# A change to a kernel

A Trainium2 kernel in Tile for eight cores. Each change is traced through the code before it is run; then its result is given, and at the end why.

## The inputs

From the reference program:

~~~python
kernel_name = 'mk_adaln_d2_jaxref_r8_0b6299'
~~~

The reference program's inputs, by name, type and shape, before any split over the cores:

~~~text
L0_attn_x: bfloat16 [2, 1024, 256]
L0_attn_Wq: bfloat16 [256, 256]
L0_attn_bq: bfloat16 [256]
L0_attn_Wk: bfloat16 [256, 256]
L0_attn_bk: bfloat16 [256]
L0_attn_Wv: bfloat16 [256, 256]
L0_attn_bv: bfloat16 [256]
L0_attn_Wo: bfloat16 [256, 256]
L0_attn_bo: bfloat16 [256]
L0_ffn_Wg: bfloat16 [256, 8]
L0_ffn_w1: bfloat16 [8, 256, 896]
L0_ffn_w3: bfloat16 [8, 256, 896]
L0_ffn_w2: bfloat16 [8, 896, 256]
L0_c: bfloat16 [2, 256]
L0_wmod: bfloat16 [256, 1536]
L1_attn_Wq: bfloat16 [256, 256]
L1_attn_Wk: bfloat16 [256, 256]
L1_attn_Wv: bfloat16 [256, 256]
L1_attn_Wo: bfloat16 [256, 256]
L1_attn_gamma: bfloat16 [16]
L1_attn_beta: bfloat16 [16]
L1_ffn_gate_w: bfloat16 [4, 16, 256]
L1_ffn_expert_w: bfloat16 [4, 16, 256, 256]
L1_c: bfloat16 [2, 256]
L1_wmod: bfloat16 [256, 1536]
~~~

## The kernel

This version passes the check below. Parts that the changes do not touch are left out, as marked.

~~~python
from contextlib import ExitStack
import numpy as np
from concourse import bass, mybir
from concourse.kernels.custom_comms.mesh import tile_mesh_alltoall_device, tile_mesh_allgather_device
GRP = [list(range(8))]
ALL = ("core_a", "core_b", "hbm")
f32, f16, bf, i32 = mybir.dt.float32, mybir.dt.float16, mybir.dt.bfloat16, mybir.dt.int32
AF = mybir.ActivationFunctionType
OP = mybir.AluOpType
AX = mybir.AxisListType
CAP = 96
SAFE = 70.0
def input_shard_spec():
    hd = (("core_b", "hbm"), None)
    return {
        "L0_attn_x": (None, ALL, None),
        "L0_attn_Wq": hd, "L0_attn_Wk": hd, "L0_attn_Wv": hd,
        "L0_attn_bq": (("core_b", "hbm"),), "L0_attn_bk": (("core_b", "hbm"),),
        "L1_attn_Wq": hd, "L1_attn_Wk": hd, "L1_attn_Wv": hd,
        "L1_ffn_expert_w": (None, ALL, None, None),
    }
def _consts():
# ... lines 23 to 54 left out
    cs = np.tile(np.concatenate([np.repeat(np.cos(fr), 2, 0), np.repeat(np.sin(fr), 2, 0)]), (4, 1))
# ... lines 56 to 58 left out
    c["late"] = [("idb", eye, bf), ("tri", np.triu(np.ones((128, 128))), bf), ("pc", pc, f16), ("rep", rep, bf), ("nrm", nrm, bf), ("blk", blk, f16),
                 ("ut", np.concatenate([np.triu(np.ones((128, 128)), 1), np.ones((128, 128))], 1), f16),
                 ("iota", np.tile(np.arange(CAP)[None] - 2000.0, (128, 1)), f16), ("idf", eye, f32)]
    return c
def kernel(tc, ins, outs):
    nc = tc.nc
    V, A, T, G, S = nc.vector, nc.scalar, nc.tensor, nc.gpsimd, nc.sync
    ET = mybir.EngineType
    with tc.sbuf_pool(name="cp", bufs=1) as cp, tc.sbuf_pool(name="wp", bufs=2) as wp, \
            tc.manual_schedule(engines={ET.PE, ET.Activation, ET.DVE}):
        _body(tc, ins, outs, cp, wp)
def _body(tc, ins, outs, cp, wp):
    nc = tc.nc
    V, A, T, G, S = nc.vector, nc.scalar, nc.tensor, nc.gpsimd, nc.sync
    def sb(shape, dt, name, **kw):
        return cp.tile(shape, dt, name=name, **kw)
    def after(dma, inst):
        tc.add_manual_dep(dma.ins, inst.ins.name, mybir.DependencyInfo(mybir.DependencyClass.Sync, mybir.DependencyReason.DATA), reason="pace the loads")
    cons = {}
    CON = _consts()
    def load_consts(eng, group):
        parts = []
        for n, a, dt in CON[group]:
            parts.append(np.ascontiguousarray(np.asarray(a).astype(mybir.dt.np(dt))).view(np.uint16))
        a = np.ascontiguousarray(np.concatenate(parts, 1))
        t = sb([128, a.shape[1]], bf, "c_" + group, tag="c_" + group)
# ... lines 85 to 96 left out
        A.dma_start(out=c4[:, 0, :, b], in_=ins["L0_c"][b, :].rearrange("(k p) -> p k", p=128))
# ... lines 98 to 102 left out
        G.dma_start(out=c4[:, 1, :, b], in_=ins["L1_c"][b, :].rearrange("(k p) -> p k", p=128))
# ... lines 104 to 108 left out
        G.dma_start(out=bqk[:, i:i + 1], in_=ins["L0_attn_b" + n][:].unsqueeze(1))
# ... lines 110 to 117 left out
    bob = sb([128, 256], bf, "bob")
    S.dma_start(out=bob[:], in_=ins["L0_attn_bo"][:].unsqueeze(0).to_broadcast([128, 256]))
    zrow = sb([1, 512], f16, "zrow")
    V.memset(zrow[:], 0.0)
    onesh = sb([128, 128], f16, "onesh")
    V.memset(onesh[:], 1.0)
    onesf = sb([128, 128], f32, "onesf")
    G.memset(onesf[:], 1.0)
    tiny = sb([128, 2], f32, "tiny")
    V.memset(tiny[:], 1.0)
# ... lines 128 to 135 left out
    def late_loads():
        r = [S.dma_start(out=ewr[:], in_=ins["L1_ffn_expert_w"][:, :, :, :].rearrange("l e (h o) d -> o l e h d", h=2)),
             S.dma_start(out=wmod[:, 1], in_=ins["L1_wmod"][:, :].rearrange("(k p) n -> p k n", p=128)),
             S.dma_start(out=wo[:, 1], in_=ins["L1_attn_Wo"][:, :].rearrange("(k p) n -> p k n", p=128)),
             S.dma_start(out=gwr[:], in_=ins["L1_ffn_gate_w"][:, :, :].rearrange("l e d -> e l d")),
             S.dma_start(out=wgb[:], in_=ins["L0_ffn_Wg"][:, :].rearrange("(k p) n -> p k n", p=128)),
             S.dma_start(out=gbt0[:, 0:1], in_=ins["L1_attn_gamma"][:].unsqueeze(1)),
             S.dma_start(out=gbt0[:, 1:2], in_=ins["L1_attn_beta"][:].unsqueeze(1))]
        for i, n in enumerate("qkv"):
            r.append(S.dma_start(out=qkv[1][:, i], in_=ins["L1_attn_W" + n][:, :]))
        r.append(S.dma_start(out=boc[:], in_=ins["L0_attn_bo"][:].rearrange("(k p) -> p k", p=128)))
        return r
    w1, w3, w2 = [], [], []
    wfull = []
    def alloc_moe(hf):
        t1_ = sb([128, 4, 2, 896], bf, "w1_%d" % hf, tag="s1_%d" % hf)
        t3_ = sb([128, 4, 2, 896], bf, "w3_%d" % hf, tag="s3_%d" % hf)
        t2_ = sb([128, 4, 7, 256], bf, "w2_%d" % hf, tag="s2_%d" % hf)
        wfull.append((t1_, t3_, t2_))
        for i in range(4):
            w1.append(t1_[:, i])
            w3.append(t3_[:, i])
            w2.append(t2_[:, i])
    def load_moe(j):
        e = j // 3
        if j % 12 == 0:
            alloc_moe(j // 12)
        dst, n = ((w3, "w3"), (w2, "w2"), (w1, "w1"))[j % 3]
        return S.dma_start(out=dst[e], in_=ins["L0_ffn_" + n][e, :, :].rearrange("(k p) n -> p k n", p=128))
    def sqrt_preload():
        A.activation(tiny[:, 1:2], tiny[:, 0:1], AF.Sqrt)
    def exp_preload():
        A.activation(tiny[:, 1:2], tiny[:, 0:1], AF.Exp)
    def ln_stats(xt):
        st = wp.tile([128, 2, 6], f32, name="st", tag="st")
        mv = wp.tile([128, 2, 2], f32, name="mv", tag="mv")
        for b in range(2):
            V.bn_stats(st[:, b, :], xt[:, b, :])
        for b in range(2):
            V.bn_aggr(mv[:, b, :], st[:, b, :])
        r = wp.tile([128, 2], f32, name="rs", tag="rs")
        A.activation(r[:], mv[:, :, 1], AF.Sqrt, bias=eps[:])
        return mv, r
    cur = {}
    npool = [0]
    def phase(nbig, nsm):
        if "st" in cur:
            cur["st"].close()
        st = ExitStack()
        npool[0] += 1
        if nbig:
            cur["b"] = st.enter_context(tc.psum_pool(name="pb%d" % npool[0], bufs=nbig))
        cur["s"] = st.enter_context(tc.psum_pool(name="ps%d" % npool[0], bufs=nsm))
        cur["st"] = st
    def big(name):
        return cur["b"].tile([128, 2, 512], f32, name=name, tag="big")
    def sm(name, dt=f32):
        return cur["s"].tile([128, 512 if dt == f32 else 1024], dt, name=name, tag="sm")
    phase(1, 6)
    if True:
        def warm(n, rhs=None):
            for _ in range(n):
                T.matmul(sm("pwarm")[:], lhsT=onesh[:], rhs=WoT[0][:].rearrange("p k o -> p (k o)") if rhs is None else rhs, start=True, stop=True)
# ... lines 199 to 201 left out
        def silu_c(l):
            o = slice(4 * l, 4 * l + 4)
            V.tensor_scalar(e4[:, o], e4[:, o], 1.0, None, OP.add)
            V.reciprocal(e4[:, o], e4[:, o])
            V.tensor_tensor(sT_[:].rearrange("p l k b -> p (l k b)")[:, o], c8[:, o], e4[:, o], OP.mult)
        exp_preload()
        A.activation(e4[:, 0:4], c8[:, 0:4], AF.Exp, scale=-1.0)
        sqrt_preload()
        st = wp.tile([128, 2, 6], f32, name="st", tag="st")
        mv = wp.tile([128, 2, 2], f32, name="mv", tag="mv")
        V.bn_stats(st[:, 0, :], x[:, 0, :])
        V.bn_stats(st[:, 1, :], x[:, 1, :])
        V.bn_aggr(mv[:, 0, :], st[:, 0, :])
        V.bn_aggr(mv[:, 1, :], st[:, 1, :])
        silu_c(0)
        sT = sT_
        r0 = wp.tile([128, 2], f32, name="rs", tag="rs")
        A.activation(r0[:], mv[:, :, 1], AF.Sqrt, bias=eps[:])
        exp_preload()
        A.activation(e4[:, 4:8], c8[:, 4:8], AF.Exp, scale=-1.0)
        xn0 = sb([128, 2, 256], f16, "xn0")
        V.reciprocal(r0[:], r0[:])
        for b in range(2):
            V.tensor_scalar(xn0[:, b, :], x[:, b, :], mv[:, b, 0:1], r0[:, b:b + 1], OP.subtract, OP.mult)
        modT = sb([128, 2, 6, 2, 2], f32, "modT")
        pm_ = {}
        def mod_mm(l, mods):
            pm = sm("pm%d" % l)
            for m in mods:
                for ch in range(2):
                    for k in range(2):
                        T.matmul(pm[:, (m * 2 + ch) * 2:(m * 2 + ch) * 2 + 2], lhsT=wmod[:, l, k, m * 256 + ch * 128:m * 256 + ch * 128 + 128],
                                 rhs=sT[:, l, k, :], start=(k == 0), stop=(k == 1))
            pm_[l, mods[0]] = pm
        def mod_copy(l, mods):
            pm = pm_[l, mods[0]]
            a, b = mods[0], mods[-1] + 1
            V.tensor_copy(modT[:, l, a:b], pm[:, 4 * a:4 * b].rearrange("p (m c b) -> p m c b", c=2, b=2))
        def mod_fin(l, mods):
            if l == 0:
                mod_copy(l, mods)
            for m in mods:
                if m in (1, 4):
                    V.tensor_scalar(modT[:, l, m], modT[:, l, m], 1.0, None, OP.add)
                if m in (2, 5):
                    u = wp.tile([128, 4], f32, name="u", tag="gu")
                    g2 = wp.tile([128, 4], f32, name="g2", tag="gg")
# ... lines 249 to 254 left out
        def bc_diag(l, m):
            d = wp.tile([128, 2, 2, 128], f16, name="dg", tag="dg", bufs=2)
            for b in range(2):
                for ch in range(2):
                    (G if l else V).tensor_scalar(d[:, b, ch, :], cons["idh"], modT[:, l, m, ch, b:b + 1], None, OP.mult)
            dgs[l, m] = d
        def bc_mm(l, m):
            pm = sm("pbc")
            T.matmul(pm[:], lhsT=onesh[:], rhs=dgs[l, m][:].rearrange("p b c f -> p (b c f)"), start=True, stop=True)
            pm_["bc", l, m] = pm
        def bc_fin(l, m, out, eng=None):
            (eng.copy if eng is A else V.tensor_copy)(out[:], pm_["bc", l, m][:].rearrange("p (b d) -> p b d", b=2))
        def send_h(l, xn):
            hs = wp.tile([128, 8, 2, 128], f16, name="hs", tag="hs", bufs=1)
            h1 = wp.tile([128, 2, 2, 128], f16, name="h1", tag="h1", bufs=1)
# ... lines 270 to 273 left out
            for b in range(2):
                for k in range(2):
# ... lines 276 to 278 left out
                    else:
                        A.activation(h1[:, b, k, :], src, AF.Identity, bias=modT[:, l, 0, k, b:b + 1], scale=modT[:, l, 1, k, b:b + 1])
                V.tensor_copy(hs[:, 4 * b:4 * b + 4].rearrange("p r k t -> p r (k t)"),
                              h1[:, b].rearrange("p k t -> p (k t)").unsqueeze(1).to_broadcast([128, 4, 256]))
            hT = wp.tile([128, 8, 2, 128], f16, name="hT", tag="hT", bufs=1)
            tile_mesh_alltoall_device(tc, hT[:].rearrange("p r k t -> p r (k t)"), hs[:].rearrange("p r k t -> p r (k t)"), replica_groups=GRP)
# ... lines 285 to 296 left out
        V.tensor_copy(WT0[:, 0], pw[:, 0, 0:320])
        A.copy(WT0[:, 1], pw[:, 1, 0:320])
        pbias = sm("pbias")
        T.matmul(pbias[:, 0:2], lhsT=sel[0:64, 0:128], rhs=bqk[:], start=True, stop=True)
# ... lines 301 to 307 left out
        def wo_mm(l):
            pt = sm("ptw", bf)
            for k in range(2):
                for oh in range(2):
                    T.transpose(pt[:, k * 256 + oh * 128:k * 256 + oh * 128 + 128], wo[:, l, oh, 128 * k:128 * k + 128], cons["idb"])
            pm_["wo", l] = pt
        def wo_fin(l):
            (A.copy if l == 0 else V.tensor_copy)(WoT[l][:], pm_["wo", l][:, 0:512].rearrange("p (k o) -> p k o", k=2))
        Osb = sb([128, 8, 4, 16], f16, "Osb")
        Oall = sb([128, 8, 64], f16, "Oall")
        iters = []
        def attention(l, QT, KT, Vt, dq, bg):
# ... lines 320 to 322 left out
            def pv(item):
                P, i, qc, hp, q0, Ops = item
                for hh in range(2):
                    h = 2 * hp + hh
                    for j in range(q0 // 128, 4):
                        T.matmul(Ops[:, (j * 4 + h) * 17:(j * 4 + h) * 17 + 17], lhsT=P[:, hh, j * 128 - q0:j * 128 - q0 + 128],
                                 rhs=Vt[:, i, h, :], start=False, stop=(i == [t for t in orders[qc] if t <= 4 * qc + j][-1]), skip_group_check=True)
                if i == orders[qc][-1] and hp == 1:
                    o3 = Ops[:, 0:272].rearrange("p (n c) -> p n c", c=17)
                    rc = wp.tile([128, 16], f32, name="rc", tag="rc")
# ... lines 333 to 337 left out
                    V.tensor_tensor(Osb[:, 4 * qc:4 * qc + 4].rearrange("p j h c -> p (j h) c"), o3[:, :, 0:16],
                                    rc[:].unsqueeze(2).to_broadcast([128, 16, 16]), OP.mult)
            n = 0
            for qc in range(2):
                Ops = sm("Ops")
                T.matmul(Ops[:, 0:272], lhsT=zrow[:, 0:128], rhs=zrow[:, 0:272], start=True, stop=True, skip_group_check=True)
                for i in orders[qc]:
# ... lines 345 to 347 left out
                    for hp in range(2):
                        St = big("St")
                        Sts.append(St)
                        for hh in range(2):
                            h = 2 * hp + hh
# ... lines 353 to 356 left out
                    for hp in range(2):
                        St = Sts[hp]
                        P = wp.tile([128, 2, 512], bf, name="P", tag="P", bufs=4)
                        if l == 0:
                            iters.append(A.activation(P[:, :, 0:w], St[:, :, 0:w], AF.Exp, scale=0.25))
                        elif n in (8, 11, 14):
                            sq = wp.tile([128, 2, 512], bf, name="sq", tag="hs", bufs=1)
                            V.tensor_copy(sq[:], St[:])
                            V.tensor_tensor(P[:], sq[:], sq[:], OP.mult)
                        else:
                            iters.append(A.activation(P[:, :, 0:w], St[:, :, 0:w], AF.Square))
                        if i >= 4 * qc:
                            V.tensor_tensor(P[:, :, 0:128], P[:, :, 0:128], cons["tri"].unsqueeze(1).to_broadcast([128, 2, 128]), OP.mult)
                        pend.append((P, i, qc, hp, q0, Ops))
                        for f in bg.get(n, ()):
                            f()
# ... lines 373 to 378 left out
        def out_proj(l, WoG, res, xo, mid=lambda: None, post=lambda OT: None):
            pts = [sm("pto", f16), sm("pto", f16)]
            for b in range(2):
                for k in range(2):
                    T.transpose(pts[b][:, k * 128:(k + 1) * 128],
                                Oall[:, 4 * b + 2 * k:4 * b + 2 * k + 2, :], cons["idh"])
            mid()
            OT = wp.tile([128, 4, 128], f16, name="OT", tag="OT", bufs=1)
            got[0] = V.tensor_copy(OT[:, 0:2], pts[0][:, 0:256].rearrange("p (n t) -> p n t", n=2))
            A.copy(OT[:, 2:4], pts[1][:, 0:256].rearrange("p (n t) -> p n t", n=2))
            pos_ = [sm("po"), sm("po")]
            for b in range(2):
                for k in range(2):
                    T.matmul(pos_[b][:, 0:256], lhsT=OT[:, 2 * b + k, :], rhs=WoG[:, b, k, :], start=(k == 0), stop=(k == 1))
            post(OT)
            for b in range(2):
                V.tensor_tensor(xo[:, b, :], pos_[b][:, 0:256], res[:, b, :], OP.add)
        rope = cons["rope"]
        QT = sb([128, 1024], f16, "QT", tag="QT")
        KT = sb([128, 1024], f16, "KT", tag="KT")
        def proj_T(hT, WT, c0, c, out):
            for k in range(2):
                T.matmul(out, lhsT=WT[:, k, c0:c0 + 128], rhs=hT[:, 4 * c:4 * c + 4, k, :], start=(k == 0), stop=(k == 1))
        def proj_v(c):
            pv_ = sm("pv0")
            for i in range(4):
                for k in range(2):
                    T.matmul(pv_[:, 64 * i:64 * i + 64], lhsT=hT[:, 4 * c + i, k, :], rhs=WT0[:, k, 256:320], start=(k == 0), stop=(k == 1))
            V.tensor_copy(V0[:, 4 * c:4 * c + 4, :, 0:16], pv_[:, 0:256].rearrange("p (i h c) -> p i h c", i=4, h=4))
        kst = [None, None]
        def softmax_exact():
            wide = sb([128, 1920], bf, "wide", tag="c_rope")
            qh = wp.tile([32, 2, 1024], f16, name="qh", tag="hs", bufs=1)
# ... lines 412 to 414 left out
            V.memset(wide[:, 1024:1920], -1e30)
            V.tensor_scalar(wide[:, 896:1024], pt[:, 0:128], 1.0, 1e30, OP.subtract, OP.mult)
            with tc.For_i(0, 4) as h:
                for w, src in enumerate((QT, KT)):
# ... lines 419 to 422 left out
                with tc.For_i(0, 8) as q:
# ... lines 424 to 428 left out
                    nmx = wp.tile([128, 1], f32, name="nmx", tag="nm8")
                    V.tensor_reduce(nmx[:], s_, axis=AX.X, op=OP.max)
                    V.tensor_scalar(nmx[:], nmx[:], -0.25, None, OP.mult)
                    P = wp.tile([128, 1024], bf, name="Pq", tag="P", bufs=4)
                    A.activation(P[:], s_, AF.Exp, bias=nmx[:], scale=0.25)
                    pt = sm("ptq", bf)
                    for i in range(8):
                        T.transpose(pt[:, 128 * i:128 * i + 128], P[:, 128 * i:128 * i + 128], cons["idb"])
                    PT = wp.tile([128, 8, 128], bf, name="PTq", tag="P", bufs=4)
# ... lines 438 to 441 left out
                    rcq = wp.tile([128, 1], f32, name="rcq", tag="nm8")
                    V.reciprocal(rcq[:], po[:, 16:17])
                    V.tensor_scalar(Osb[:, bass.ds(q, 1), bass.ds(h, 1), :].rearrange("p a b c -> p (a b c)"), po[:, 0:16], rcq[:], None, OP.mult)
        def qk_k(c):
            cs = slice(512 * c, 512 * c + 512)
            pk = sm("pk")
            proj_T(hT, WT0, 128, c, pk[:])
            kst[c] = wp.tile([128, 512], f16, name="kst", tag="kst", bufs=2)
            V.scalar_tensor_tensor(kst[c][:], pk[:], bias[:, 1:2], rope[:, cs], OP.add, OP.mult)
        def qk_q(c):
            cs = slice(512 * c, 512 * c + 512)
            pq = sm("pq")
            proj_T(hT, WT0, 0, c, pq[:])
            V.scalar_tensor_tensor(QT[:, cs], pq[:], bias[:, 0:1], rope[:, cs], OP.add, OP.mult)
        def qk_both_mm(c):
            pb = big("pkq")
            proj_T(hT, WT0, 128, c, pb[:, 0, :])
            proj_T(hT, WT0, 0, c, pb[:, 1, :])
            pm_["qk"] = pb
        def qk_both(c):
            cs = slice(512 * c, 512 * c + 512)
            pb = pm_["qk"]
            kst[c] = wp.tile([128, 512], f16, name="kst", tag="kst", bufs=2)
            V.scalar_tensor_tensor(kst[c][:], pb[:, 0, :], bias[:, 1:2], rope[:, cs], OP.add, OP.mult)
            V.scalar_tensor_tensor(QT[:, cs], pb[:, 1, :], bias[:, 0:1], rope[:, cs], OP.add, OP.mult)
        def qk_b(c, eng):
            cs = slice(512 * c, 512 * c + 512)
            pf = sm("pf")
            T.matmul(pf[:], lhsT=cons["fold"], rhs=kst[c][:], start=True, stop=True)
            if eng is A:
                A.copy(KT[:, cs], pf[:])
            else:
                V.tensor_copy(KT[:, cs], pf[:])
        bc = {k: sb([128, 2, 256], f32, "bc_" + k) for k in ("sb0", "cb0", "gb0", "gb1")}
        ga = {}
        WoG = [sb([128, 2, 2, 256], f16, "WoG%d" % l) for l in range(2)]
        xres = sb([128, 2, 256], f32, "xres")
        def ga_tile(l):
            ga[l] = sb([128, 2, 256], f32, "ga%d" % l, tag="ga")
            return ga[l]
        def wog(l):
            for b in range(2):
                G.tensor_tensor(WoG[l][:, b], WoT[l][:], ga[l][:, b, :].unsqueeze(1).to_broadcast([128, 2, 256]), OP.mult)
        def xres_mm():
            pr = sm("pr")
            for k in range(2):
                T.matmul(pr[:, 0:256], lhsT=bvc[:, k:k + 1].to_broadcast([128, 128]), rhs=WoT[0][:, k, :], start=(k == 0), stop=(k == 1))
            pm_["xr"] = pr
        def xres_fin():
            tb = wp.tile([128, 256], f32, name="tb", tag="tb", bufs=1)
            V.tensor_tensor(tb[:], pm_["xr"][:, 0:256], bob[:], OP.add)
            for b, e in ((0, V), (1, G)):
                e.tensor_tensor(xres[:, b, :], ga[0][:, b, :], tb[:], OP.mult)
                e.tensor_tensor(xres[:, b, :], xres[:, b, :], x[:, b, :], OP.add)
        wsend = [sb([128, 1024], bf, "wsend%d" % l) for l in range(4)]
        EW = []
        def ew_mm(l):
            pt = sm("pte", bf)
            for dh in range(2):
                for e in range(2):
                    for oh in range(2):
                        o = dh * 512 + e * 256 + oh * 128
                        T.transpose(pt[:, o:o + 128], ewr[:, l, e, oh, 128 * dh:128 * dh + 128], cons["idb"])
            pm_["ew", l] = pt
        def ew_fin(l):
            pt = pm_["ew", l]
            A.copy(wsend[l][:], pt[:])
        gwT = sb([128, 4, 2, 32], f16, "gwT")
        def gw_mm():
            pt = sm("ptg", bf)
            for l in range(4):
                for k in range(2):
                    o = (l * 2 + k) * 16
                    T.transpose(pt[:, o:o + 16], gwr[:, l, 128 * k:128 * k + 128], cons["idb"][0:16, 0:16])
            pm_["gw"] = pt
        def gw_fin():
            gsrc = pm_["gw"][:, 0:128].rearrange("p (l k e) -> p l k e", l=4, k=2)
            V.tensor_copy(gwT[:, :, :, 0:16], gsrc)
            V.tensor_scalar(gwT[:, :, :, 16:32], gsrc, -1.0, None, OP.mult)
        wgf = sb([128, 2, 8], f32, "wgf")
        WT1 = sb([128, 2, 320], f16, "WT1")
        mG = sb([64, 128], f16, "mG")
        gbt = sb([64, 2], f32, "gbt")
        bet = sb([64, 1], f16, "bet")
        def wt1_a():
            pg = sm("pgb")
            T.matmul(pg[0:64, 0:2], lhsT=cons["rep"][0:16, :], rhs=gbt0[:], start=True, stop=True)
            V.tensor_copy(gbt[:], pg[0:64, 0:2])
            V.tensor_copy(bet[:], gbt[:, 1:2])
            V.tensor_scalar(mG[:], cons["pc"][0:64, :], gbt[:, 0:1], None, OP.mult)
        def wt1_b():
            pw0, pw1 = sm("pw1a"), sm("pw1b")
            for k, pw in enumerate((pw0, pw1)):
                ks = slice(128 * k, 128 * k + 128)
                for i in range(2):
                    T.matmul(pw[:, 128 * i:128 * i + 128], lhsT=qkv[1][:, i, ks], rhs=mG[:], start=True, stop=True)
                T.matmul(pw[:, 256:320], lhsT=qkv[1][:, 2, ks], rhs=sel[0:64, 128:192], start=True, stop=True)
            T.matmul(pw1[:, 320:321], lhsT=cons["pc"][0:64, :], rhs=bet[:], start=True, stop=True)
            pm_["wt1"] = (pw0, pw1)
        def wt1_c():
            for k in range(2):
                V.tensor_copy(WT1[:, k], pm_["wt1"][k][:, 0:320])
            V.tensor_copy(bias[:, 3:4], pm_["wt1"][1][:, 320:321])
        loads = [0]
        def nload():
            if loads[0] < 24:
                r = load_moe(loads[0])
                if iters:
                    after(r, iters[-1])
                loads[0] += 1
        wgp = sb([128, 2, 2, 24], f32, "wgp")
        s01 = sb([128, 2, 24], f32, "s01")
        tbc = sb([128, 2], f32, "tbc")
        gs = [sb([128, 2, 2, 8], f32, "gs%d" % i) for i in range(2)]
        g3 = [sb([128, 2, 2, 3, 8], bf, "g3%d" % i) for i in range(2)]
        wgf4 = sb([128, 2, 2, 8], f32, "wgf4")
        WGG = sb([128, 2, 2, 2, 8], f16, "WGG")
        xl = sb([128, 2, 8], f32, "xl")
        def tbc_mm():
            p = sm("ptb")
            for oh in range(2):
                for k in range(2):
                    T.matmul(p[:, oh:oh + 1], lhsT=WoT[0][:, k, 128 * oh:128 * oh + 128], rhs=bvc[:, k:k + 1], start=(k == 0), stop=(k == 1))
            V.tensor_tensor(tbc[:], p[:, 0:2], boc[:], OP.add)
        def wgp_a():
            V.tensor_copy(wgf[:], wgb[:])
            for b in range(2):
                for k in range(2):
                    V.tensor_scalar(wgp[:, b, k, 0:8], wgf[:, k, :], modT[:, 0, 4, k, b:b + 1], None, OP.mult)
                    V.tensor_scalar(wgp[:, b, k, 8:16], wgf[:, k, :], modT[:, 0, 3, k, b:b + 1], None, OP.mult)
        def wgg_a():
            for b in range(2):
                for k in range(2):
                    G.tensor_scalar(gs[1][:, b, k, :], wgp[:, b, k, 0:8], modT[:, 0, 2, k, b:b + 1], None, OP.mult)
            G.tensor_copy(wgp[:, :, :, 16:24], gs[1][:])
        def wgg_t():
            for k in range(2):
                G.tensor_scalar(wgp[:, :, k, 16:24], wgp[:, :, k, 16:24], tbc[:, k:k + 1], None, OP.mult)
        def wgg_s():
            G.tensor_copy(gs[0][:], wgp[:, :, :, 0:8])
            for t, g in zip(gs, g3):
                for i in range(3):
                    G.tensor_copy(g[:, :, :, i, :], t[:])
                    if i < 2:
                        G.tensor_tensor(t[:], t[:], g[:, :, :, i, :], OP.subtract)
        def wgp_b():
            p = sm("ps01")
            for k in range(2):
                T.matmul(p[:, 0:48].rearrange("p (b e) -> p b e", b=2), lhsT=onesf[:], rhs=wgp[:, :, k, :], start=(k == 0), stop=(k == 1))
            v = p[:, 0:48].rearrange("p (b e) -> p b e", b=2)
            A.activation(s01[:, :, 0:8], v[:, :, 0:8], AF.Copy, scale=-1.0)
            A.copy(s01[:, :, 8:24], v[:, :, 8:24])
        def wgg_b():
            p = sm("pwgg")
            for b in range(2):
                for k in range(2):
                    for oh in range(2):
                        c = 24 * (2 * b + k)
                        T.matmul(p[:, c:c + 24], lhsT=wo[:, 0, oh, 128 * k:128 * k + 128], rhs=g3[1][:, b, oh].rearrange("p s e -> p (s e)"), start=(oh == 0), stop=(oh == 1))
            V.tensor_reduce(wgf4[:].rearrange("p b k e -> p (b k) e"), p[:, 0:96].rearrange("p (n s e) -> p n e s", n=4, s=3), axis=AX.X, op=OP.add)
        def wgg_c():
            V.tensor_copy(WGG[:, :, :, 0, :], wgf4[:])
            V.tensor_tensor(WGG[:, :, :, 1, :], wgf4[:], WGG[:, :, :, 0, :], OP.subtract)
        def xl_a():
            p = sm("pxT", bf)
            for b in range(2):
                for k in range(2):
                    T.transpose(p[:, 128 * (2 * b + k):128 * (2 * b + k) + 128], x[:, b, 128 * k:128 * k + 128], cons["idb"])
            pm_["xT"] = p
        def xl_b(xT):
            p = sm("pxl")
            for b in range(2):
                for k in range(2):
                    T.matmul(p[:, 24 * b:24 * b + 24], lhsT=xT[:, 2 * b + k, :], rhs=g3[0][:, b, k].rearrange("p s e -> p (s e)"), start=(k == 0), stop=(k == 1))
            return p
        def xl_c(p):
            V.tensor_reduce(xl[:], p[:, 0:48].rearrange("p (b s e) -> p b e s", b=2, s=3), axis=AX.X, op=OP.add)
            V.tensor_tensor(xl[:], xl[:], s01[:, :, 16:24], OP.add)
        bc_diag(0, 2)
        wo_mm(0)
        warm(2, wmod[:, 0, 0, 0:512])
        bc_mm(0, 2)
        wo_fin(0)
        bc_fin(0, 2, ga_tile(0), A)
        wog(0)
        qk_k(0)
        qk_q(0)
        qk_b(0, A)
        proj_v(0)
        sqn = sb([128, 2, 1024], bf, "sqn", tag="c_rope")
        mxn = sb([128, 3], f32, "mxn")
        fl = sb([1, 2], f32, "fl")
        flag = sb([128, 2], i32, "flag")
        flv = {}
        def guard_sq():
            G.tensor_tensor(sqn[:, 0], QT[:], QT[:], OP.mult)
            G.tensor_tensor(sqn[:, 1], KT[:], KT[:], OP.mult)
        def guard_mm():
            pn = sm("pn")
            for w in range(2):
                for i in range(8):
                    T.matmul(pn[:, 32 * w + 4 * i:32 * w + 4 * i + 4], lhsT=sqn[:, w, 128 * i:128 * i + 128], rhs=cons["nrm"][:, 4 * w:4 * w + 4], start=True, stop=True)
            V.tensor_reduce(mxn[:, 0:2], pn[:, 0:64].rearrange("p (w n) -> p w n", w=2), axis=AX.X, op=OP.max)
        def guard_flag():
            pn = sm("pn")
            for w in range(2):
                T.matmul(pn[0:1, 128 * w:128 * w + 128], lhsT=mxn[:, w:w + 1], rhs=cons["idf"], start=True, stop=True)
            V.tensor_reduce(fl[0:1, 0:2], pn[0:1, 0:256].rearrange("p (w n) -> p w n", w=2), axis=AX.X, op=OP.max)
            V.tensor_scalar(flag[0:1, 0:1], fl[0:1, 0:1], fl[0:1, 1:2], SAFE * SAFE, OP.mult, OP.is_gt)
        def load_flag(i):
            flv[i] = nc.values_load(flag[0:1, i:i + 1], min_val=0, max_val=256,
                                    skip_runtime_bounds_check_because="a count of at most 256 rows")
        phase(3, 2)
        bg = {
            0: [lambda: [after(r, iters[-1]) for r in late_loads()]],
            "S0": [lambda: qk_both_mm(1)],
            1: [lambda: qk_both(1)],
            "S2": [lambda: qk_b(1, V), guard_sq],
            8: [lambda: bc_diag(0, 3)],
            10: [lambda: proj_v(1)],
            11: [wgp_a],
            12: [guard_mm],
            14: [lambda: bc_mm(0, 3), lambda: bc_fin(0, 3, bc["sb0"])],
            15: [lambda: bc_diag(0, 4), wgg_a],
            16: [guard_flag],
            17: [wgg_s],
            19: [lambda: bc_diag(0, 5)],
            20: [lambda: bc_mm(0, 4), lambda: bc_fin(0, 4, bc["cb0"]), lambda: load_flag(0)],
        }
        for it in (5, 7, 8, 10, 11, 13, 14, 16):
            bg.setdefault(it, []).append(nload)
        attention(0, QT, KT, V0, None, bg)
        with tc.If(flv[0] > 0):
            softmax_exact()
        sqrt_preload()
        tile_mesh_alltoall_device(tc, Oall[:], Osb[:].rearrange("p j h c -> p j (h c)"), replica_groups=GRP)
        phase(2, 4)
        wt1_a()
        xres_mm()
        tbc_mm()
        wgg_b()
        xres_fin()
        wgg_t()
        xT = sb([128, 4, 128], bf, "xT", tag="QT")
        mod_mm(1, [0, 1, 2, 3, 4, 5])
        mod_copy(1, [0, 1, 2, 3, 4, 5])
        x2 = sb([128, 2, 256], f32, "x2", tag="x2")
        pxl = []
        def logits(OT):
            A.copy(xT[:], pm_["xT"][:, 0:512].rearrange("p (n t) -> p n t", n=4))
            wgg_c()
            wgp_b()
            pl = pm_["pl"] = sm("pl")
            for b in range(2):
                for k in range(2):
                    for i in range(2):
                        T.matmul(pl[:, 8 * b:8 * b + 8], lhsT=OT[:, 2 * b + k, :], rhs=WGG[:, b, k, i, :], start=(k + i == 0), stop=(k + i == 2))
            pxl.append(xl_b(xT))
            ew_mm(3)
        out_proj(0, WoG[0], xres, x2, xl_a, logits)
        while loads[0] < 24:
            r_ = load_moe(loads[0])
            after(r_, got[0])
            loads[0] += 1
        st = wp.tile([128, 2, 6], f32, name="st", tag="st")
        mv = wp.tile([128, 2, 2], f32, name="mv", tag="mv")
        r = wp.tile([128, 2], f32, name="rs", tag="rs")
        for b in range(2):
            V.bn_stats(st[:, b, :], x2[:, b, :])
        V.bn_aggr(mv[:, 0, :], st[:, 0, :])
        lastx2 = V.bn_aggr(mv[:, 1, :], st[:, 1, :])
        A.activation(r[:], mv[:, :, 1], AF.Sqrt, bias=eps[:])
        ew_mm(0)
        A.activation(tiny[:, 1:2], tiny[:, 0:1], AF.Silu)
        ew_fin(3)
        ew_fin(0)
        lg = sb([128, 2, 8], f32, "lg")
        mx = sb([128, 2, 8], f32, "mx")
        mask = sb([128, 2, 8], f16, "mask")
        lg0 = sb([128, 2, 8], f32, "lg0")
        xl_c(pxl[0])
        V.tensor_tensor(lg0[:].rearrange("p b e -> p (b e)"), pm_["pl"][:, 0:16], xl[:].rearrange("p b e -> p (b e)"), OP.add)
        for b in range(2):
            V.scalar_tensor_tensor(lg0[:, b, :], s01[:, b, 0:8], mv[:, b, 0:1], lg0[:, b, :], OP.mult, OP.add)
        h2 = sb([128, 2, 256], f32, "h2", tag="KT")
        h2h = sb([128, 2, 256], f16, "h2h")
        V.reciprocal(r[:], r[:])
        for b in range(2):
            V.scalar_tensor_tensor(lg[:, b, :], lg0[:, b, :], r[:, b:b + 1], s01[:, b, 8:16], OP.mult, OP.add)
        V.scalar_tensor_tensor(h2[:, 0, :], x2[:, 0, :], mv[:, 0, 0:1], bc["cb0"][:, 0, :], OP.subtract, OP.mult)
        G.tensor_tensor(h2[:, 0, :], h2[:, 0, :], r[:, 0:1].to_broadcast([128, 256]), OP.mult)
        G.tensor_tensor(h2h[:, 0, :], h2[:, 0, :], bc["sb0"][:, 0, :], OP.add)
        for b in range(2):
            V.max(mx[:, b, :], lg[:, b, :])
        for b in range(2):
            V.tensor_scalar(mask[:, b, :], lg[:, b, :], mx[:, b, 1:2], None, OP.is_ge)
        ut = cons["ut"]
        pp = sm("pp")
        for b in range(2):
            T.matmul(pp[:, 16:24], lhsT=ut[:, 128:256], rhs=mask[:, b, :], start=(b == 0), stop=(b == 1))
        T.matmul(pp[:, 0:8], lhsT=ut[:, 0:128], rhs=mask[:, 0, :], start=True, stop=True)
        T.matmul(pp[:, 8:16], lhsT=ut[:, 0:128], rhs=mask[:, 1, :], start=True, stop=False)
        T.matmul(pp[:, 8:16], lhsT=ut[:, 128:256], rhs=mask[:, 0, :], start=False, stop=True)
        nm = sb([128, 2], f32, "nm")
        V.tensor_tensor(nm[:], mx[:, :, 0], mx[:, :, 1], OP.add)
        V.tensor_scalar(nm[:], nm[:], -0.5, None, OP.mult)
        ex = sb([128, 2, 8], f32, "ex")
        for b in range(2):
            A.activation(ex[:, b, :], lg[:, b, :], AF.Tanh, bias=nm[:, b:b + 1])
        V.scalar_tensor_tensor(h2[:, 1, :], x2[:, 1, :], mv[:, 1, 0:1], bc["cb0"][:, 1, :], OP.subtract, OP.mult)
        V.scalar_tensor_tensor(h2h[:, 1, :], h2[:, 1, :], r[:, 1:2], bc["sb0"][:, 1, :], OP.mult, OP.add)
        ew_mm(1)
        pos = sb([128, 2, 8], f16, "pos")
        V.scalar_tensor_tensor(pos[:].rearrange("p b e -> p (b e)"), mask[:].rearrange("p b e -> p (b e)"), -2000.0, pp[:, 0:16], OP.mult, OP.add)
        Sel = wp.tile([128, 2, 8, CAP], f16, name="Sel", tag="hT", bufs=1)
        Xg = [wp.tile([128, 2, 4, CAP], f16, name="Xg%d" % i, tag=("hs", "Xg")[i], bufs=1) for i in range(2)]
        def make_sel(hf, b):
            es = slice(4 * hf, 4 * hf + 4)
            V.tensor_tensor(Sel[:, b, es], cons["iota"].unsqueeze(1).to_broadcast([128, 4, CAP]),
                            pos[:, b, es].unsqueeze(2).to_broadcast([128, 4, CAP]), OP.is_equal)
        def make_xg(hf):
            for k in range(2):
                px = sm("px")
                for b in range(2):
                    T.matmul(px[:, 0:4 * CAP], lhsT=h2h[:, b, 128 * k:128 * k + 128], rhs=Sel[:, b, 4 * hf:4 * hf + 4, :], start=(b == 0), stop=(b == 1))
                o = Xg[hf][:, k]
                i_ = px[:, 0:4 * CAP].rearrange("p (e s) -> p e s", e=4)
                if k == 0:
                    V.tensor_copy(o, i_)
                else:
                    A.copy(o, i_)
        make_sel(0, 0)
        make_sel(0, 1)
        make_xg(0)
        ew_fin(1)
# ... lines 777 to 784 left out
        def selT_mm(b):
            pt = sm("psel", f16)
            for e in range(8):
                T.transpose(pt[0:CAP, 128 * e:128 * e + 128], Sel[:, b, e, :], cons["idh"])
            V.tensor_copy(SelT[:, b], pt[0:CAP, :].rearrange("p (e t) -> p e t", e=8))
        wsl = sb([CAP, 8], f32, "wsl")
        def make_wsl():
            pz = sm("pz")
            for e in range(8):
                for b in range(2):
                    T.matmul(pz[0:CAP, e:e + 1], lhsT=Sel[:, b, e, :], rhs=cw[:, b, e:e + 1], start=(b == 0), stop=(b == 1))
            V.tensor_copy(wsl[:], pz[0:CAP, 0:8])
# ... lines 797 to 799 left out
        def moe_up(e):
# ... lines 801 to 806 left out
            sl = wp.tile([128, 7 * CAP], f32, name="sl", tag="P", bufs=4)
            g = wp.tile([128, 7 * CAP], f16, name="g", tag="g")
# ... lines 809 to 813 left out
        def moe_down(e):
            py = sm("py")
            for m in range(7):
                T.matmul(py[0:CAP, 0:256], lhsT=gt[e][:, CAP * m:CAP * m + CAP], rhs=w2[e][:, m, :], start=(m == 0), stop=(m == 6))
            y = wp.tile([CAP, 2, 256], f16, name="y", tag="y")
            for b in range(2):
                V.scalar_tensor_tensor(y[:, b, :], py[0:CAP, 0:256], wsl[:, e:e + 1], bc["gb0"][0:CAP, b, :], OP.mult, OP.mult)
            yt[e] = y
        def moe_comb(e):
            if e == 0:
                pc2[0] = sm("pc0")
                pc2[1] = sm("pc1")
            for b in range(2):
                T.matmul(pc2[b][:, 0:256], lhsT=SelT[:, b, e, :], rhs=yt[e][:, b, :], start=(e == 0), stop=(e == 7))
        def moe_more():
            def flat(ap):
                return ap.rearrange("p o c -> p (o c)")
            with tc.For_i(0, -(-256 // CAP) - 1):
                V.tensor_scalar(pos[:], pos[:], -float(CAP), None, OP.add)
                for hf in range(2):
                    t1, t3, t2 = wfull[hf]
                    with tc.For_i(0, 4) as e:
                        ex1 = bass.ds(e + 4 * hf, 1)
                        px = big("pxm")
                        for b in range(2):
                            V.tensor_tensor(Sel[:, b, 0, :], cons["iota"], pos[:, b, ex1].to_broadcast([128, CAP]), OP.is_equal)
                        for k in range(2):
                            for b in range(2):
# ... lines 842 to 856 left out
                        sl = wp.tile([128, 7 * CAP], f32, name="sl", tag="P", bufs=4)
                        g = wp.tile([128, 7 * CAP], f16, name="g", tag="g")
# ... lines 859 to 865 left out
                        y = wp.tile([CAP, 2, 256], f16, name="y", tag="y")
                        pm = big("pmm")
                        for b in range(2):
                            V.scalar_tensor_tensor(y[:, b, :], py[0:CAP, 0, 0:256], wsl[:, 0:1], bc["gb0"][0:CAP, b, :], OP.mult, OP.mult)
                        for b in range(2):
                            T.matmul(pm[:, b, 0:256], lhsT=SelT[:, b, 0, :], rhs=y[:, b, :], start=True, stop=True)
                            V.tensor_tensor(x2[:, b, :], x2[:, b, :], pm[:, b, 0:256], OP.add)
        def gather_ew(l):
            EW.append(sb([128, 8, 1024], bf, "EW%d" % l, tag=("s1_0", "s3_0", "s2_0", "s1_1")[l]))
            tile_mesh_allgather_device(tc, EW[l][:], wsend[l][:], "R p f -> S p R f", replica_groups=GRP)
        for e in range(8):
            moe_up(e)
            if e == 0:
# ... lines 879 to 882 left out
                bc_mm(0, 5)
                bc_fin(0, 5, bc["gb0"])
                mod_fin(1, [0, 1, 2, 3, 4, 5])
                ew_mm(2)
# ... lines 887 to 900 left out
        for b in range(2):
            V.tensor_tensor(x3[:, b, :], pc2[b][:, 0:256], x2[:, b, :], OP.add)
        mv, r = ln_stats(x3)
        V.reciprocal(r[:], r[:])
        xn1 = sb([128, 2, 256], f16, "xn1")
        for b in range(2):
            V.tensor_scalar(xn1[:, b, :], x3[:, b, :], mv[:, b, 0:1], r[:, b:b + 1], OP.subtract, OP.mult)
        hT = send_h(1, xn1)
        bc_diag(1, 2)
# ... lines 910 to 928 left out
        def l1_qk_mm(c):
            pb = big("pkq1")
            proj_T(hT, WT1, 128, c, pb[:, 0, :])
            proj_T(hT, WT1, 0, c, pb[:, 1, :])
            pm_["qk1"] = pb
        def l1_qk(c):
            cs = slice(512 * c, 512 * c + 512)
            pb = pm_["qk1"]
            A.activation(KT1[:, cs], pb[:, 0, :], AF.Identity, bias=bias[:, 3:4])
            V.tensor_scalar(QT1[:, cs], pb[:, 1, :], bias[:, 3:4], None, OP.add)
        def l1_sq(c):
            cs = slice(512 * c, 512 * c + 512)
            E_ = G if c else V
            E_.tensor_tensor(q2[:, c, 1, :], QT1[:, cs], QT1[:, cs], OP.mult)
            E_.tensor_tensor(q2[:, c, 0, :], KT1[:, cs], KT1[:, cs], OP.mult)
        def l1_v(c):
# ... lines 945 to 955 left out
            vv = V1[:, 4 * c:4 * c + 4].rearrange("p i h c -> p (i h) c")
            V.tensor_tensor(vv[:, :, 0:16], pv1[:, 0:256].rearrange("p (n c) -> p n c", c=16), rk[:, c, :].unsqueeze(2).to_broadcast([128, 16, 16]), OP.mult)
            V.tensor_copy(vv[:, :, 16], rk[:, c, :])
        l1_qk_mm(0)
        l1_qk(0)
        l1_sq(0)
        attention(1, QT1, KT1, V1, dq, {
# ... lines 963 to 967 left out
            14: [lambda: bc_mm(1, 2), lambda: bc_fin(1, 2, ga_tile(1)), lambda: wog(1)],
            16: [lambda: bc_mm(1, 5), lambda: bc_fin(1, 5, bc["gb1"])],
        })
        tile_mesh_alltoall_device(tc, Oall[:], Osb[:].rearrange("p j h c -> p j (h c)"), replica_groups=GRP)
        phase(0, 8)
        gather_ew(2)
        gather_ew(3)
        x4 = sb([128, 2, 256], f32, "x4", tag="x2")
        warm(2)
        out_proj(1, WoG[1], x3, x4)
        warm(6)
    if True:
        bank = sm
        mv, r = ln_stats(x4)
        exp_preload()
        V.reciprocal(r[:], r[:])
# ... lines 984 to 986 left out
        for b in range(2):
            V.tensor_scalar(h4[:, b, :], x4[:, b, :], mv[:, b, 0:1], r[:, b:b + 1], OP.subtract, OP.mult)
            hTt[b] = wp.tile([128, 2, 128], f16, name="fT%d" % b, tag="fT%d" % b)
            for k in range(2):
                s_ = pts[b][:, k * 128:(k + 1) * 128]
                T.transpose(s_, h4[:, b, 128 * k:128 * k + 128], cons["idf"])
        for b in range(2):
            for k in range(2):
# ... lines 995 to 997 left out
                else:
                    A.activation(hTt[b][:, k, :], s_, AF.Identity, bias=modT[:, 1, 3, k, b:b + 1], scale=modT[:, 1, 4, k, b:b + 1])
        wd = [None, None]
        state = [None, None]
        def gate_mm(l, b):
            pg = bank("pg")
            state[b] = pg
            for k in range(2):
                T.matmul(pg[:, 0:32], lhsT=hTt[b][:, k, :], rhs=gwT[:, l, k, :], start=(k == 0), stop=(k == 1))
        def gate(b):
            pg = state[b]
            m8 = wp.tile([128, 8], f32, name="m8", tag="m8")
            V.max(m8[:], pg[:, 0:16])
            nm8 = wp.tile([128, 1], f32, name="nm8", tag="nm8")
            V.tensor_reduce(nm8[:], pg[:, 16:32], axis=AX.X, op=OP.min)
            E = wp.tile([128, 16], f32, name="E", tag="E")
            se = wp.tile([128, 1], f32, name="se", tag="se")
            mk = wp.tile([128, 16], f32, name="mk", tag="mk")
            V.tensor_scalar(mk[:], pg[:, 0:16], m8[:, 7:8], None, OP.is_ge)
            A.activation(E[:], pg[:, 0:16], AF.Exp, bias=nm8[:], accum_out=se[:])
            state[b] = (mk, E, se)
        def gate2(b, between=lambda: None):
            mk, E, se = state[b]
            V.reciprocal(se[:], se[:])
            between()
            wd[b] = wp.tile([128, 16], f32, name="wd", tag="wd%d" % b)
            V.scalar_tensor_tensor(wd[b][:], E[:], se[:], mk[:], OP.mult, OP.mult)
        def tail_add(l, b, ca, cb, acp, between=lambda: None):
            V.tensor_tensor(ca[:], ca[:], acp[:, 0, :], OP.add)
            between()
            if l < 3:
                hn = wp.tile([128, 256], f16, name="hn", tag="hn")
                V.tensor_tensor(hn[:], ca[:], cb[:], OP.add)
                state[b] = hn
            else:
                V.tensor_tensor(ca[:], ca[:], cb[:], OP.add)
                V.tensor_tensor(ca[:], ca[:], bc["gb1"][:, b, :], OP.mult)
                ob = wp.tile([128, 256], bf, name="ob", tag="ob%d" % b)
                V.tensor_tensor(ob[:], ca[:], x4[:, b, :], OP.add)
                tile_mesh_allgather_device(tc, oa[b][:], ob[:], "R p f -> S p R f", replica_groups=GRP)
                S.dma_start(out=outs[0][b, :, :].rearrange("(r p) d -> p r d", p=128), in_=oa[b][:])
        def tail_mm(b):
            hn = state[b]
            pt = bank("ptn", f16)
            for k in range(2):
                T.transpose(pt[:, 128 * k:128 * k + 128], hn[:, 128 * k:128 * k + 128], cons["idh"])
            state[b] = pt
        def tail_copy(b):
            nT = wp.tile([128, 2, 128], f16, name="nT", tag="fT%d" % b)
            A.copy(nT[:], state[b][:, 0:256].rearrange("p (k t) -> p k t", k=2))
            hTt[b] = nT
        oa = [sb([128, 8, 256], bf, "oa%d" % b, tag="s%d_1" % (2 + b)) for b in range(2)]
# ... lines 1050 to 1054 left out
        for l in range(4):
            for b in range(2):
                ca = wp.tile([128, 256], f32, name="ca", tag="ca")
                cb = wp.tile([128, 256], f32, name="cb", tag="cb")
                acp = wp.tile([128, 2, 256], f32, name="acp", tag="acp")
                more = prev is not None and prev[0] < 3
                tps = []
                def mm(p):
                    pe = bank("pe")
                    for k in range(2):
                        T.matmul(pe[:], lhsT=hTt[b][:, k, :], rhs=EW[l][:, p, 512 * k:512 * k + 512], start=(k == 0), stop=(k == 1))
                    return pe
                def act(p, pe):
                    tp = wp.tile([128, 2, 256], f32, name="tp", tag="P", bufs=4)
                    for i in range(2):
                        A.mul(tp[:, i, :], pe[:, 256 * i:256 * i + 256], wd[b][:, 2 * p + i:2 * p + i + 1])
                    tps.append(tp)
                def dve(p, pe, cols=(0, 1)):
                    for i in cols:
                        c_ = (ca, cb)[i]
                        V.scalar_tensor_tensor(c_[:], pe[:, 256 * i:256 * i + 256], wd[b][:, 2 * p + i:2 * p + i + 1],
                                               tps[0][:, i, :] if p == 4 else c_[:], OP.mult, OP.add)
# ... lines 1077 to 1109 left out
        tail_add(*prev)
    cur["st"].close()
~~~

## The check

Each version is built for the chip and then run in the instruction-level simulator with its race detector on. The run must end, and the outputs must be finite and agree with the reference within bounds. A version can fail by a data race, a semaphore race, a deadlock, NaN or inf, wrong values, a read of memory that it has not written, or a refusal by the build. The simulator fills memory that was never written with NaN and refuses most reads of bytes that still belong to an earlier tile. Tile gives a tile its slot at its first write; tiles of one tag take their slots in the order in which the code first writes them, while other ready work may be reordered; a deadlock over slots is found when the kernel is built.

## Change 1, to the kernel above

~~~diff
--- before.py
+++ after.py
@@ -549,9 +549,10 @@
                 if iters:
                     after(r, iters[-1])
                 loads[0] += 1
-        wgp = sb([128, 2, 2, 24], f32, "wgp")
-        s01 = sb([128, 2, 24], f32, "s01")
+        wgp = sb([128, 2, 2, 16], f32, "wgp")
+        s01 = sb([128, 2, 16], f32, "s01")
         tbc = sb([128, 2], f32, "tbc")
+        tbh = sb([128, 2, 2], f16, "tbh")
         gs = [sb([128, 2, 2, 8], f32, "gs%d" % i) for i in range(2)]
         g3 = [sb([128, 2, 2, 3, 8], bf, "g3%d" % i) for i in range(2)]
         wgf4 = sb([128, 2, 2, 8], f32, "wgf4")
@@ -563,6 +564,8 @@
                 for k in range(2):
                     T.matmul(p[:, oh:oh + 1], lhsT=WoT[0][:, k, 128 * oh:128 * oh + 128], rhs=bvc[:, k:k + 1], start=(k == 0), stop=(k == 1))
             V.tensor_tensor(tbc[:], p[:, 0:2], boc[:], OP.add)
+            G.tensor_copy(tbh[:, 0], tbc[:])
+            G.tensor_tensor(tbh[:, 1], tbc[:], tbh[:, 0], OP.subtract)
         def wgp_a():
             V.tensor_copy(wgf[:], wgb[:])
             for b in range(2):
@@ -573,10 +576,6 @@
             for b in range(2):
                 for k in range(2):
                     G.tensor_scalar(gs[1][:, b, k, :], wgp[:, b, k, 0:8], modT[:, 0, 2, k, b:b + 1], None, OP.mult)
-            G.tensor_copy(wgp[:, :, :, 16:24], gs[1][:])
-        def wgg_t():
-            for k in range(2):
-                G.tensor_scalar(wgp[:, :, k, 16:24], wgp[:, :, k, 16:24], tbc[:, k:k + 1], None, OP.mult)
         def wgg_s():
             G.tensor_copy(gs[0][:], wgp[:, :, :, 0:8])
             for t, g in zip(gs, g3):
@@ -587,10 +586,9 @@
         def wgp_b():
             p = sm("ps01")
             for k in range(2):
-                T.matmul(p[:, 0:48].rearrange("p (b e) -> p b e", b=2), lhsT=onesf[:], rhs=wgp[:, :, k, :], start=(k == 0), stop=(k == 1))
-            v = p[:, 0:48].rearrange("p (b e) -> p b e", b=2)
-            A.activation(s01[:, :, 0:8], v[:, :, 0:8], AF.Copy, scale=-1.0)
-            A.copy(s01[:, :, 8:24], v[:, :, 8:24])
+                T.matmul(p[:, 0:32].rearrange("p (b e) -> p b e", b=2), lhsT=onesf[:], rhs=wgp[:, :, k, :], start=(k == 0), stop=(k == 1))
+            V.tensor_copy(s01[:], p[:, 0:32].rearrange("p (b e) -> p b e", b=2))
+            G.tensor_scalar(s01[:, :, 0:8], s01[:, :, 0:8], -1.0, None, OP.mult)
         def wgg_b():
             p = sm("pwgg")
             for b in range(2):
@@ -612,11 +610,13 @@
             p = sm("pxl")
             for b in range(2):
                 for k in range(2):
-                    T.matmul(p[:, 24 * b:24 * b + 24], lhsT=xT[:, 2 * b + k, :], rhs=g3[0][:, b, k].rearrange("p s e -> p (s e)"), start=(k == 0), stop=(k == 1))
+                    T.matmul(p[:, 24 * b:24 * b + 24], lhsT=xT[:, 2 * b + k, :], rhs=g3[0][:, b, k].rearrange("p s e -> p (s e)"), start=(k == 0), stop=False)
+                for k in range(2):
+                    for i in range(2):
+                        T.matmul(p[:, 24 * b:24 * b + 24], lhsT=tbh[:, i, k:k + 1].to_broadcast([128, 128]), rhs=g3[1][:, b, k].rearrange("p s e -> p (s e)"), start=False, stop=(k + i == 2))
             return p
         def xl_c(p):
             V.tensor_reduce(xl[:], p[:, 0:48].rearrange("p (b s e) -> p b e s", b=2, s=3), axis=AX.X, op=OP.add)
-            V.tensor_tensor(xl[:], xl[:], s01[:, :, 16:24], OP.add)
         bc_diag(0, 2)
         wo_mm(0)
         warm(2, wmod[:, 0, 0, 0:512])
@@ -665,6 +665,7 @@
             15: [lambda: bc_diag(0, 4), wgg_a],
             16: [guard_flag],
             17: [wgg_s],
+            18: [wgp_b],
             19: [lambda: bc_diag(0, 5)],
             20: [lambda: bc_mm(0, 4), lambda: bc_fin(0, 4, bc["cb0"]), lambda: load_flag(0)],
         }
@@ -678,10 +679,9 @@
         phase(2, 4)
         wt1_a()
         xres_mm()
+        xres_fin()
         tbc_mm()
         wgg_b()
-        xres_fin()
-        wgg_t()
         xT = sb([128, 4, 128], bf, "xT", tag="QT")
         mod_mm(1, [0, 1, 2, 3, 4, 5])
         mod_copy(1, [0, 1, 2, 3, 4, 5])
@@ -690,13 +690,12 @@
         def logits(OT):
             A.copy(xT[:], pm_["xT"][:, 0:512].rearrange("p (n t) -> p n t", n=4))
             wgg_c()
-            wgp_b()
+            pxl.append(xl_b(xT))
             pl = pm_["pl"] = sm("pl")
             for b in range(2):
                 for k in range(2):
                     for i in range(2):
                         T.matmul(pl[:, 8 * b:8 * b + 8], lhsT=OT[:, 2 * b + k, :], rhs=WGG[:, b, k, i, :], start=(k + i == 0), stop=(k + i == 2))
-            pxl.append(xl_b(xT))
             ew_mm(3)
         out_proj(0, WoG[0], xres, x2, xl_a, logits)
         while loads[0] < 24:
@@ -706,8 +705,11 @@
         st = wp.tile([128, 2, 6], f32, name="st", tag="st")
         mv = wp.tile([128, 2, 2], f32, name="mv", tag="mv")
         r = wp.tile([128, 2], f32, name="rs", tag="rs")
-        for b in range(2):
-            V.bn_stats(st[:, b, :], x2[:, b, :])
+        lg0 = sb([128, 2, 8], f32, "lg0")
+        V.bn_stats(st[:, 0, :], x2[:, 0, :])
+        xl_c(pxl[0])
+        V.bn_stats(st[:, 1, :], x2[:, 1, :])
+        V.tensor_tensor(lg0[:].rearrange("p b e -> p (b e)"), pm_["pl"][:, 0:16], xl[:].rearrange("p b e -> p (b e)"), OP.add)
         V.bn_aggr(mv[:, 0, :], st[:, 0, :])
         lastx2 = V.bn_aggr(mv[:, 1, :], st[:, 1, :])
         A.activation(r[:], mv[:, :, 1], AF.Sqrt, bias=eps[:])
@@ -718,9 +720,6 @@
         lg = sb([128, 2, 8], f32, "lg")
         mx = sb([128, 2, 8], f32, "mx")
         mask = sb([128, 2, 8], f16, "mask")
-        lg0 = sb([128, 2, 8], f32, "lg0")
-        xl_c(pxl[0])
-        V.tensor_tensor(lg0[:].rearrange("p b e -> p (b e)"), pm_["pl"][:, 0:16], xl[:].rearrange("p b e -> p (b e)"), OP.add)
         for b in range(2):
             V.scalar_tensor_tensor(lg0[:, b, :], s01[:, b, 0:8], mv[:, b, 0:1], lg0[:, b, :], OP.mult, OP.add)
         h2 = sb([128, 2, 256], f32, "h2", tag="KT")
@@ -728,7 +727,7 @@
         V.reciprocal(r[:], r[:])
         for b in range(2):
             V.scalar_tensor_tensor(lg[:, b, :], lg0[:, b, :], r[:, b:b + 1], s01[:, b, 8:16], OP.mult, OP.add)
-        V.scalar_tensor_tensor(h2[:, 0, :], x2[:, 0, :], mv[:, 0, 0:1], bc["cb0"][:, 0, :], OP.subtract, OP.mult)
+        G.scalar_tensor_tensor(h2[:, 0, :], x2[:, 0, :], mv[:, 0, 0:1], bc["cb0"][:, 0, :], OP.subtract, OP.mult)
         G.tensor_tensor(h2[:, 0, :], h2[:, 0, :], r[:, 0:1].to_broadcast([128, 256]), OP.mult)
         G.tensor_tensor(h2h[:, 0, :], h2[:, 0, :], bc["sb0"][:, 0, :], OP.add)
         for b in range(2):
~~~

### Trace

**Step 1. Hunks in order.**
- `wgp` shrinks to [128,2,2,16] and `s01` to [128,2,16]; new `tbh` is f16 [128,2,2].
- `tbc_mm` gains two GpSimd ops that write `tbh`.
- `wgg_a` loses its copy into `wgp[..., 16:24]`; `wgg_t` is removed.
- `wgp_b` uses PSUM columns 0:32; VectorE evacuates them and GpSimd negates the first 8.
- `xl_b` adds four matmuls per `b` from `tbh` and `g3[1]`; `xl_c` loses its add.
- `bg` gets `18: [wgp_b]`.
- `xres_fin` moves before `tbc_mm`; the call to `wgg_t` goes.
- `logits` drops `wgp_b` and puts `xl_b` before `pl` (tag "sm").
- `lg0`, `xl_c` and the `pl` add move between the two `bn_stats`.
- The first write of `h2` (tag "KT") moves to `G.scalar_tensor_tensor`.

**Step 2. Does anything still use columns 16:24?** The old readers were the `wgp_b` matmul, `A.copy(s01[:, :, 8:24], ...)` and the add in `xl_c`; all three are changed. The remaining readers of `s01` take `0:8` and `8:16`, and `wgg_s` takes `wgp[:, :, :, 0:8]`. All lie inside 16 columns.

**Step 3. Is the new algebra the old term?** Before, ones times `wgp[..., 16:24]` gave the sum over 256 channels of `tbc * gs[1]`, with `gs[1]` copied in `wgg_a` before `wgg_s` reduced it in place. Now `g3[1]` holds that `gs[1]` as three bf16 pieces, and `tbh[:, 0]`, `tbh[:, 1]` hold `tbc` as an f16 head and residual. For a column broadcast over 128, `lhsT.T @ rhs` puts sum_p tbh[p,i,k]*g3[1][p,b,k,s,e] in every output row. `k` is the same channel half: `tbc[:, oh]` comes from `WoT[0][:, k, 128*oh:...]`, and `gs[1][:, b, k]` is scaled by `modT[:, 0, 2, k, ...]`. The reduce over `s` in `xl_c` sums the pieces. Value preserved, to a residual far below f16 precision.

**Step 4. Are the accumulation flags right?** For b=0: k=0 start, k=1 continues, then (k,i)=(0,0),(0,1),(1,0),(1,1), all `start=False`, with stop only at `k + i == 2`, which is (1,1). Then b=1 starts on columns 24:48. The Trainium skill's PSUM page says a first matmul clears the bank's written bits but leaves the data; group b=0 has ended, so its sums stay. `pl` is a different tile.

**Step 5. Are the new matmul operands legal?** The stationary operand is f16 [128,128] with step 0 and the moving one bf16 [128,24]. Mixing f16 with bf16 is seen in `mm`: `hTt` is f16 and `EW` bf. A step-0 stationary operand is seen in `xres_mm`, `bvc[:, k:k+1].to_broadcast([128, 128])`. Output is 48 fp32 columns, within one bank.

**Step 6. Who writes `tbh` first?** `V.tensor_tensor(tbc...)`, then `G.tensor_copy(tbh[:, 0], tbc[:])`, then the subtraction into `tbh[:, 1]`. All four columns are written, both inputs are in SBUF, and GpSimd does not touch PSUM. `tbc_mm` is called before `out_proj` calls `logits`; Tile tracks the V to G to PE dependencies, including those between GpSimd instructions.

**Step 7. Can `wgp_b` at trip 18 run in phase(3, 2)?** Banks: 3*2 + 2 = 8. Causal order gives 8 trips for qc=0 and 16 for qc=1, so trip 18 lies in qc=1; the order lists are left out. `Ops` holds one sm slot. The other last served `guard_flag` at 16, whose `pn` is released by `V.tensor_reduce(fl...)`. `ps01` takes it, `V.tensor_copy(s01[:], ...)` releases it, and `pbc` follows at 20. PE depends on `wgp_a` at 11 and the early `onesf` memset. The VectorE copy comes after the PE matmul in the code, so no cycle forms. The output `p[:, 0:32]` as (b e) matches rhs `wgp[:, :, k, :]`, [128,2,16].

**Step 8. Does the negation hit the right part?** VectorE writes all of `s01` as a plain copy; GpSimd multiplies `s01[:, :, 0:8]` by -1.0. The old code did the same through `scale=-1.0`. `lg0` reads it much later, after the GpSimd write through Tile's dependency.

**Step 9. Could phase(2, 4) run out of sm slots?** Order: pgb, pr, ptb, pwgg, pm1, pto, pto, pxT, po, po, pxl, pl, pte. All through pm1 are evacuated by VectorE before `out_proj`. pto0, pto1, pxT and po0 fill four slots. po1 needs a pto slot, freed by the VectorE or ScalarE copies into `OT`. pxl takes the other pto slot; pl takes that of pxT, freed by `A.copy(xT...)`. Live: po0, po1, pxl, pl. `pte` of `ew_mm(3)` waits for po0, which VectorE frees in `xo[:, 0]`; before that VectorE has only `wgg_c`, fed by the finished `wgg_b`. The pte of `ew_mm(0)` takes po1's slot. No cycle.

**Step 10. Do the moved VectorE reads block?** `xl_c(pxl[0])` needs pxl, which precedes pte in the PE queue. PE gets there with xT from ScalarE and `tbh` from GpSimd, neither of which needs this point of VectorE. The `lg0` add reads `pl`, also ahead of pte, and pte waits only for the earlier `xo` add. `lg0` is now allocated above its use.

**Step 11. Is `xres_fin` early enough and late enough?** It reads `pm_["xr"]`, set by `xres_mm` just above, and `ga[0]`, `bob`, `x`, all older. `out_proj` reads `xres` later.

**Step 12. Is the `h2` move legal?** `G.scalar_tensor_tensor(h2[:, 0, :], x2[:, 0, :], mv[:, 0, 0:1], bc["cb0"][:, 0, :], ...)`: every operand is an `sb` or `wp` tile in SBUF, f32, with equal widths of 256. `bc["cb0"]` was copied from PSUM at trip 20. The KT slot is released by layer 0's readers, finished before this; the next two GpSimd ops read `h2` in order. Is the opcode itself open to GpSimd? Every other printed use is on VectorE, and the b=0 path splits its second half into `tensor_tensor` ops, which may be cost or may be a limit. The Trainium skill does not say that GpSimd lacks it; this stays the one open point.

**Step 13. Weighing.** Values, slots and dependencies close on printed lines. The riskiest new access is the `tbh` read in `xl_b`, closed by the two GpSimd writes in `tbc_mm`. A build refusal of the GpSimd opcode is possible but no line supports it firmly. The forecast is that the version passes.

Verdict before the run: it passes the check (chance of passing: 64 in 100).

### Result

The version was refused by the build.

~~~text
ValueError: I-1024: Engine Pool is invalid for TensorScalarPtr instruction. Must be DVE. A scalar_tensor_tensor runs only on the Vector engine (DVE), and the compiler refuses the program. Use nc.vector.scalar_tensor_tensor
~~~

## Trying a fix

Step 12 left the GpSimd opcode open, and the build now settles it. Engine Pool is G, and the refused instruction is the single printed `G.scalar_tensor_tensor`, for `h2[:, 0, :]`; change 1 set this off by replacing V with G there. Every other printed `scalar_tensor_tensor` is on V. A repair must keep `(x2 - mean) * cb0` in that order on an engine that accepts it. Returning the line to V would build too, but would undo the move of this half to GpSimd. A `G.tensor_scalar` with subtract and a `G.tensor_tensor` with mult keep it there, and `wgg_a` and `wog` already use both forms on G.

~~~diff
--- before.py
+++ after.py
@@ -728,5 +728,6 @@
         for b in range(2):
             V.scalar_tensor_tensor(lg[:, b, :], lg0[:, b, :], r[:, b:b + 1], s01[:, b, 8:16], OP.mult, OP.add)
-        G.scalar_tensor_tensor(h2[:, 0, :], x2[:, 0, :], mv[:, 0, 0:1], bc["cb0"][:, 0, :], OP.subtract, OP.mult)
+        G.tensor_scalar(h2[:, 0, :], x2[:, 0, :], mv[:, 0, 0:1], None, OP.subtract)
+        G.tensor_tensor(h2[:, 0, :], h2[:, 0, :], bc["cb0"][:, 0, :], OP.mult)
         G.tensor_tensor(h2[:, 0, :], h2[:, 0, :], r[:, 0:1].to_broadcast([128, 256]), OP.mult)
         G.tensor_tensor(h2h[:, 0, :], h2[:, 0, :], bc["sb0"][:, 0, :], OP.add)
~~~

Both replacement forms already run on GpSimd in this kernel, all operands are f32 in SBUF, and Tile orders the in-place reads of `h2`. No tile or PSUM slot is added. The build stopped early, so the new `tbh` matmuls, the move of `wgp_b` to trip 18 and the new slot order have not yet been run. Their flags, slots and values recount cleanly, so a hidden second fault is possible but less likely than a pass. Chance of passing: 85 in 100.

The patched version passed the check.

The run confirms that the refused opcode was the only fault the check finds, and that the rest of change 1 passes with it; the patched version was not run on a chip. The patch cures the fault and keeps the work on GpSimd, giving up the fusion for one more Pool instruction. Putting the line back on `V` is the other place. The `G.tensor_scalar` in `wgg_a` multiplies, and no printed one before the patch subtracts, so those lines alone did not show the subtract form on GpSimd; the passing run does. "must keep `(x2 - mean) * cb0` in that order" is too strict: only the product with `r` has to be kept, up to rounding.

## Why change 1 failed

The rule that decides is the build's own, given in its message: a `scalar_tensor_tensor` is a Vector-engine instruction, whatever the shapes, dtypes and memory of its operands. Before the change the line was issued on `V`, and only the two `tensor_tensor` ops that follow it were on `G`. The patch leaves GpSimd one op with a per-partition scalar and one with two tensors, so it removes the refused instruction and leaves the check as it was.

On a chip. The build refuses this version, so no program exists and nothing reaches a chip.

The trace in hindsight. Step 12 reached the deciding line and asked whether the opcode is open to GpSimd, then left it unresolved, and step 13 counted it as a pass. Legal operands do not show that an engine accepts the opcode. No printed line states the rule, but the passing code pointed to it: every printed `scalar_tensor_tensor` is issued on `V`, while the printed elementwise calls on `G` are `tensor_tensor`, `tensor_scalar`, `tensor_copy` and `memset`. In the b=0 path the first `h2` op was on `V` and only the two `tensor_tensor` ops on `G`, though the b=1 path fuses the same work in a `V.scalar_tensor_tensor`. Step 12 named cost or a limit as the reason and did not weigh one against the other.

Step 2 omits a use of the old columns: `wgg_t` read and wrote `wgp[:, :, k, 16:24]`. It is removed as well, so the conclusion stands. Step 1 misplaces two lines: only `xl_c(pxl[0])` moves between the two `bn_stats`; `lg0` is allocated before the first, and the `pl` add comes after the second. Nothing in the verdict turns on it, and the patched version keeps these lines and passes.

To carry over. When a change moves an instruction to another engine, check that the engine accepts that opcode, apart from its operands' memory and dtype. A `scalar_tensor_tensor` belongs on VectorE; on GpSimd the build refuses it.
